# A change to a kernel

A Trainium2 kernel in raw Bass for eight cores. Each change is traced through the code before it is run; then its result is given, and at the end why.

## The inputs

From the reference program:

~~~python
kernel_name = 'mk_seq_postln_d1_jaxref_2048_f8dc83'
def setup_inputs(seed: int = 0):
    np.random.seed(seed)
    _w = jnp.asarray
    def _L0_attn_setup():
        import jax, jax.numpy as jnp
        import numpy as np
        H = 16
        QK_NOPE = 128
        QK_ROPE = 64
        QK_HEAD = 192
        V_HEAD = 128
        KV_LORA = 512
        Q_LORA = 1536
        HIDDEN = 2048
        ROPE_THETA = 500000.0
        EPS = 1e-06
        def _rms_norm(x, w, eps=EPS):
            var = jnp.mean(x * x, axis=-1, keepdims=True)
            return w * (x * jax.lax.rsqrt(var + eps))
        def _rotate_half(x):
            d = x.shape[-1] // 2
            return jnp.concatenate([-x[..., d:], x[..., :d]], axis=-1)
        def _rope_cos_sin(T, dim, theta, dtype):
            inv_freq = 1.0 / theta ** (jnp.arange(0, dim, 2, dtype=jnp.float32) / dim)
            t = jnp.arange(T, dtype=jnp.float32)
            freqs = jnp.outer(t, inv_freq)
            emb = jnp.concatenate([freqs, freqs], axis=-1)
            return (jnp.cos(emb).astype(dtype), jnp.sin(emb).astype(dtype))
        def _apply_rope_interleave(q, k, cos, sin):
            def deint(x):
                return jnp.concatenate([x[..., 0::2], x[..., 1::2]], axis=-1)
            q, k = (deint(q), deint(k))
            cos = cos[None, None]
            sin = sin[None, None]
            q_e = q * cos + _rotate_half(q) * sin
            k_e = k * cos + _rotate_half(k) * sin
            return (q_e, k_e)
        key = jax.random.key(seed)
        ks = jax.random.split(key, 8)
        s = 0.02
        B, T = (2, 2048)
        return {'x': jax.random.normal(ks[0], (B, T, HIDDEN), jnp.float32), 'q_a_w': jax.random.normal(ks[1], (HIDDEN, Q_LORA), jnp.float32) * s, 'q_a_ln_w': jnp.ones((Q_LORA,), jnp.float32), 'q_b_w': jax.random.normal(ks[2], (Q_LORA, H * QK_HEAD), jnp.float32) * s, 'kv_a_w': jax.random.normal(ks[3], (HIDDEN, KV_LORA + QK_ROPE), jnp.float32) * s, 'kv_a_ln_w': jnp.ones((KV_LORA,), jnp.float32), 'kv_b_w': jax.random.normal(ks[4], (KV_LORA, H * (QK_NOPE + V_HEAD)), jnp.float32) * s, 'o_w': jax.random.normal(ks[5], (H * V_HEAD, HIDDEN), jnp.float32) * s}
    _L0_attn_in = _L0_attn_setup()
    def _L0_ffn_setup():
        import jax, jax.numpy as jnp
        import numpy as np
        B, T, D, F, E, K = (2, 1024, 2048, 768, 16, 2)
        key = jax.random.key(seed)
        k0, k1, k2, k3, k4 = jax.random.split(key, 5)
        scale = 0.02
        return {'x': jax.random.normal(k0, (B, T, D), dtype=jnp.float32), 'router_w': jax.random.normal(k1, (D, E), dtype=jnp.float32) * scale, 'gate_w': jax.random.normal(k2, (E, D, F), dtype=jnp.float32) * scale, 'up_w': jax.random.normal(k3, (E, D, F), dtype=jnp.float32) * scale, 'down_w': jax.random.normal(k4, (E, F, D), dtype=jnp.float32) * scale}
    _L0_ffn_in = _L0_ffn_setup()
    _d = {
        "L0_attn_x": _L0_attn_in["x"],
        "L0_attn_q_a_w": _L0_attn_in["q_a_w"],
        "L0_attn_q_a_ln_w": _L0_attn_in["q_a_ln_w"],
        "L0_attn_q_b_w": _L0_attn_in["q_b_w"],
        "L0_attn_kv_a_w": _L0_attn_in["kv_a_w"],
        "L0_attn_kv_a_ln_w": _L0_attn_in["kv_a_ln_w"],
        "L0_attn_kv_b_w": _L0_attn_in["kv_b_w"],
        "L0_attn_o_w": _L0_attn_in["o_w"],
        "L0_ffn_router_w": _L0_ffn_in["router_w"],
        "L0_ffn_gate_w": _L0_ffn_in["gate_w"],
        "L0_ffn_up_w": _L0_ffn_in["up_w"],
        "L0_ffn_down_w": _L0_ffn_in["down_w"],
    }
    _x0 = _d["L0_attn_x"]
    _d["L0_attn_x"] = jax.random.normal(jax.random.fold_in(jax.random.key(seed), 1), (8, 2048, 2048), dtype=_x0.dtype)
    del _x0
    return _d
~~~

## The kernel

This version passes the check below. Parts that the changes do not touch are left out, as marked.

~~~python
import contextlib
import numpy as np
import ml_dtypes
import concourse.bass as bass
import concourse.mybir as mybir
from concourse.alu_op_type import AluOpType as ALU
from concourse.bass_utils import run_bass_kernel_spmd
F32 = mybir.dt.float32
BF16 = mybir.dt.bfloat16
U32 = mybir.dt.uint32
AF = mybir.ActivationFunctionType
AX = mybir.AxisListType
H = 16
KV_LORA = 512
Q_LORA = 1536
D = 2048
E = 16
FF = 768
T = 2048
# ... lines 20 to 31 left out
NPR = H // 2
NTT = T // 512
NRT = T // 128
def _deint():
    return np.concatenate([np.arange(0, 64, 2), np.arange(1, 64, 2)])
def host_prep(inputs):
    d = {}
    cols = np.arange(H * 192).reshape(H, 192)
    qbp = np.concatenate([cols[:, :128].reshape(-1),
                          cols[:, 128:][:, _deint()].reshape(-1)])
    cols = np.arange(H * 256).reshape(H, 256)
# ... lines 43 to 108 left out
def fence(eng, inst, sem, n):
    inst.then_inc(sem, 1)
    eng.wait_ge(sem, n)
# ... lines 112 to 116 left out
        return nc.dram_tensor(name, shape, dt, kind="ExternalInput").ap()
    def dscr(name, shape, dt):
        return nc.dram_tensor(name, shape, dt, kind="Internal").ap()
    C.x = din("x", [T, D], F32)
    C.qa_w = din("qa_w", [NQAC, 128, NDC * 128], F32)
    C.pair_w = din("pair_w", [NPR, 128, NQAC * 384 + NKVC * 512], F32)
    C.kva_w = din("kva_w", [128, 5 * 2048], F32)
    C.o_w = din("o_w", [4, 128, NDC * 512], F32)
    C.r_w = din("r_w", [128, NDC * E], F32)
    C.gate_w = din("gate_w", [E, NFF, 128, NDC * 128], F32)
    C.up_w = din("up_w", [E, NFF, 128, NDC * 128], F32)
    C.down_w = din("down_w", [E, 4, 128, NFF * 512], F32)
    C.qa_ln = din("qa_ln", [128, NQAC], F32)
    C.kva_ln = din("kva_ln", [128, NKVC], F32)
    C.c_cos = din("c_cos", [128, T], F32)
    C.c_sin = din("c_sin", [128, T], F32)
    C.c_mask = din("c_mask", [128, 128], BF16)
    C.c_half = din("c_half", [128, 256], BF16)
    C.c_ident_bf = din("c_ident_bf", [128, 128], BF16)
    C.c_ones_bf = din("c_ones_bf", [128, 128], BF16)
    C.c_ltri = din("c_ltri", [128, 128], BF16)
    C.c_erow = din("c_erow", [128, E], F32)
    C.d_ow = dscr("d_ow", [4, 128, NDC * 512], BF16)
    C.d_ot = dscr("d_ot", [NTT, 128, H * 512], BF16)
    C.d_y1bf = dscr("d_y1bf", [T, D], BF16)
    C.d_expout = dscr("d_expout", [E * CAP + 128, D], BF16)
    C.out = nc.dram_tensor("out", [T, D], F32, kind="ExternalOutput").ap()
def stage_front(nc, C, st):
    sb = lambda n, s, dt: st.enter_context(nc.sbuf_tensor(n, s, dt))
    ps = lambda n, s, dt: st.enter_context(nc.psum_tensor(n, s, dt))
# ... lines 147 to 150 left out
    sqb = sb("f_sqb", [128, 2, 512], BF16)
    rstd = sb("f_rstd", [128, 2, 512], F32)
# ... lines 153 to 162 left out
    sem = lambda n: C.semaphore(nc, "f_" + n)
# ... lines 164 to 167 left out
    s_tr, s_te, s_mm, s_ev, s_sq, s_st = (sem("transposed"), sem("transposed_ev"), sem("group"), sem("group_ev"),
# ... lines 169 to 175 left out
    with nc.Block() as blk:
        @blk.sync
        def _(sy):
            for dst, src in [(C.ident_bf, C.c_ident_bf), (C.ones_bf, C.c_ones_bf), (C.half_t, C.c_half), (C.mask_t, C.c_mask),
                             (C.qa_ln_t, C.qa_ln), (C.kva_ln_t, C.kva_ln)]:
                sy.dma_start(dst[:], src[:]).then_inc(s_id if dst is C.ident_bf else s_cst, 16)
            for tt in range(NTT):
                if tt:
                    sy.wait_ge(s_rb, tt)
                sy.dma_start(cs[:, 0, :], C.c_cos[:, tt * 512:(tt + 1) * 512]).then_inc(s_cs, 16)
                sy.dma_start(cs[:, 1, :], C.c_sin[:, tt * 512:(tt + 1) * 512]).then_inc(s_cs, 16)
                sy.wait_ge(s_ev, tt * NG + ROPE + 1)
                rotate_half(sy, rtm, rp32, s_ro)
        @blk.gpsimd
        def _(gp):
# ... lines 191 to 215 left out
        def _(te):
# ... lines 217 to 227 left out
            def stat(tt, i):
# ... lines 229 to 236 left out
                te.wait_ge(s_sq, n + 1)
# ... lines 238 to 254 left out
            for tt in range(NTT):
                te.wait_ge(s_te, 8 * (tt + 1))
                for i in range(NG):
# ... lines 258 to 262 left out
                    if i == 8:
# ... lines 264 to 266 left out
                        te.matmul(p_r[:], C.half_t[:, 0:128], sqr[:], start=True, stop=True).then_inc(s_pk, 1)
# ... lines 268 to 272 left out
        def _(se):
            def root(p, n, k, width, s_done, c):
                se.wait_ge(s_st, n)
                fence(se, se.activation(rstd[:, k, :], p[:], AF.Ln, scale=1.0 / width, bias=C.eps_rms[:]), s_ln, c)
                se.activation(rstd[:, k, :], rstd[:, k, :], AF.Exp, scale=-0.5).then_inc(s_done, 1)
# ... lines 278 to 302 left out
            se.wait_ge(s_nq, NTT - 1)
            root(p_q, 16 * NTT, 1, Q_LORA, s_rq, 2 * NTT)
        @blk.vector
        def _(ve):
# ... lines 307 to 328 left out
            for tt in range(NTT):
                t0 = tt * 512
                for i in range(NG):
                    if i != ROPE:
# ... lines 333 to 337 left out
                        ve.tensor_tensor(sqb[:, n % 2, :], C.B[:, c:c + 512], C.B[:, c:c + 512],
                                         ALU.mult).then_inc(s_sq, 1)
# ... lines 340 to 344 left out
                    if i == 6:
# ... lines 346 to 353 left out
                        ve.tensor_tensor(sqr[:], rpb[:], rpb[:], ALU.mult).then_inc(s_s6, 1)
                    if i == 9:
                        ve.wait_ge(s_pk, tt + 1)
                        ve.tensor_reduce(krm[:, tt:tt + 1], p_r[:], AX.X, ALU.max).then_inc(s_k2, 1)
# ... lines 358 to 363 left out
            for f in range(NQAC):
                norm_q(NTT - 1, f)
            ve.wait_ge(s_k2, NTT)
            ve.tensor_reduce(C.krmax[:], krm[:], AX.X, ALU.max)
class Fence:
    def __init__(self, eng, sem):
        self.eng, self.sem, self.n = eng, sem, 0
    def __call__(self, inst):
# ... lines 372 to 379 stand in the diff
NU = 4 * len(UNITS)
STEPS = [(q, hh, kt) for q in range(NTT) for hh in range(2) for kt in range(4 * q + 4)]
NS = len(STEPS)
LAST = [i for i, (q, hh, kt) in enumerate(STEPS) if kt == 4 * q + 3]
TOTAL = sum(LENGTH[UNITS[u % 12][0]] for u in range(NU))
FILL = [sum(LENGTH[UNITS[w % 12][0]] for w in range(u)) * (NS - 6) // TOTAL for u in range(NU)]
def units_at(p, s):
    if p + 1 >= NPR:
        return []
    return [u for u in range(NU) if FILL[u] == s]
def ots_at(p, s):
    r = [(p, i) for i in range(8) if LAST[i] + 3 == s]
# ... lines 392 to 414 stand in the diff
    WQR, WKN, WKV, WP = NQAC * 256, NQAC * 384, NQAC * 384 + NKVC * 256, NQAC * 384 + NKVC * 512
    VW = 132
# ... lines 417 to 421 left out
    qr = [sb("qr0", [128, T], BF16), sb("qr1", [128, T], BF16)]
    v = [sb("v0", [128, 2, NRT, VW], BF16), sb("v1", [128, 2, NRT, VW], BF16)]
# ... lines 424 to 432 stand in the diff
    rz = sb("rz", [128, 4], F32)
    ob = sb("ob", [128, 2 * 512], BF16)
    ot = sb("ot", [128, 4 * 512], BF16)
    p_s = [ps("p_s%d" % i, [128, 512], F32) for i in range(2)]
# ... lines 437 to 453 stand in the diff
            def load(n):
                if n >= 2:
                    gp.wait_ge(s_gm, 28 * (n - 1))
                gp.dma_start(pw[n % 2][:, 0:WP], C.pair_w[n]).then_inc(s_w[n % 2], 16)
            load(1)
            gp.dma_start(C.rwt[:], C.r_w[:]).then_inc(C.s_rw, 16)
            for n in range(NPR):
                for tt in range(4):
                    tb = slice(tt * 512, tt * 512 + 512)
                    for u in UNITS:
                        if u not in SQUARE:
                            continue
                        k = SQUARE[u]
# ... lines 467 to 474 stand in the diff
                        else:
                            gp.wait_ge(s_gf, n * 28 + tt * 7 + GROUP[u] + 1)
                            src = kT[n % 2][:, hb] if u[0] == "K" else qT[n % 2][:, hb]
                        gp.tensor_tensor(d, src, src, ALU.mult).then_inc(s_sq, 1)
                if n + 2 < NPR:
                    load(n + 2)
                if n < 4:
                    gp.dma_start(C.d_ow[n], C.o_w[n]).then_inc(s_oc[n], 16)
            for dc in range(4):
                gp.wait_ge(s_oc[dc], 16)
            gp.wait_ge(s_gm, 28 * NPR)
            for dc in range(4):
                gp.dma_start(C.B[:, dc * 8192:(dc + 1) * 8192], C.d_ow[dc]).then_inc(C.s_ow[dc], 16)
        @blk.tensor
        def _(te):
            def unit(n, u):
                kind, hh = UNITS[u % 12]
                tt = u // 12
                w, t0 = pw[n % 2], tt * 512
                if (kind, hh) in GROUP:
                    g = n * 28 + tt * 7 + GROUP[kind, hh]
# ... lines 496 to 515 left out
                    else:
                        for r in range(2):
                            t1 = KVN + t0 + hh * 256 + r * 128
# ... lines 519 to 521 left out
                                              start=(c == 0), stop=(c == NKVC - 1))
                    m.then_inc(s_gm, 1)
# ... lines 524 to 545 stand in the diff
                    te.wait_ge(s_gf, 28 * (p + 1))
                    te.wait_ge(s_rr, 4 * (p + 1))
# ... lines 548 to 552 left out
                te.matmul(out, kT[p % 2][:, hh * T + kt * 128: hh * T + (kt + 1) * 128],
# ... lines 554 to 560 left out
            def av(g):
                p, (q, hh, kt) = g // NS, STEPS[g % NS]
                te.wait_ge(s_ex, g + 1)
                k = p * 8 + 2 * q + hh
                if kt == 0 and k:
                    te.wait_ge(s_n, 2 * k - 1)
                for b in range(max(kt - 4 * q, 0), 4):
                    m = te.matmul(p_a[(2 * k + b // 2) % 3][:, b % 2, :], eT[:, (g % 4) * 512 + b * 128:(g % 4) * 512 + (b + 1) * 128],
                                  v[p % 2][:, hh, kt, 0:129], start=(kt == 0 and b % 2 == 0),
# ... lines 570 to 585 stand in the diff
                for s in range(NS):
                    g = p * NS + s
                    for o in ots_at(p, s):
# ... lines 589 to 594 stand in the diff
            out_transposed(NPR - 1, 7)
        @blk.scalar
# ... lines 597 to 603 stand in the diff
            bound(0)
            for g in range(NPR * NS):
                p, (q, hh, kt) = g // NS, STEPS[g % NS]
                if g % NS == NS - 1 and p + 1 < NPR:
                    bound(p + 1)
                se.wait_ge(s_s, g + 1)
                if g >= 4:
                    se.wait_ge(s_av, g - 3)
                j = max(kt - 4 * q, 0) * 128
                se.activation(eT[:, (g % 4) * 512 + j:(g % 4 + 1) * 512], p_s[g % 2][:, j:512], AF.Exp,
                              bias=mneg[:, (p % 2) * 2 + hh:(p % 2) * 2 + hh + 1]).then_inc(s_ex, 1)
        @blk.vector
        def _(ve):
            step = Fence(ve, s_b)
            def unit(n, u):
                kind, hh = UNITS[u % 12]
                tt = u // 12
                t0 = tt * 512
                if u == 0 and n >= 2:
                    ve.wait_ge(s_av, NS * (n - 1))
                if (kind, hh) in GROUP:
# ... lines 625 to 628 left out
                    if kind == "R":
                        i = ve.tensor_scalar(r32[:], pg[:], SCALE, None, ALU.mult)
                    elif kind == "Q":
                        i = ve.tensor_scalar(qT[n % 2][:, hb], pg[:], SCALE, None, ALU.mult)
                    elif kind == "K":
                        i = ve.tensor_copy(kT[n % 2][:, hb], pg[:])
                    else:
                        k0 = tt * 4 + hh * 2
# ... lines 637 to 644 stand in the diff
                    ve.tensor_tensor(rtmp[:], rtmp[:], sinT[:, t0:t0 + 512], ALU.mult)
# ... lines 646 to 668 stand in the diff
                ve.wait_ge(s_z, 2 * k + b + 1)
                o = (i % 2) * 512 + b * 256
                ve.tensor_tensor(ob[:, o:o + 256].rearrange("p (a d) -> p a d", a=2), pa[:, :, 0:128],
# ... lines 672 to 685 stand in the diff
                    q, hh, kt = STEPS[s]
                    for o in ots_at(p, s):
# ... lines 688 to 693 stand in the diff
            out_transposed(NPR - 1, 7)
        @blk.sync
        def _(sy):
            for tt in range(NTT):
                tb = slice(tt * 512, (tt + 1) * 512)
# ... lines 699 to 702 left out
            def rows_moved(n, u):
                tt = u // 12
                if UNITS[u % 12][0] == "R":
                    if n * 4 + tt:
                        sy.wait_ge(s_rr, n * 4 + tt)
# ... lines 708 to 714 stand in the diff
                if (p, i) == (NPR - 1, 1):
                    sy.wait_ge(s_oo[0], 16 * (2 * p + 1))
                    sy.wait_ge(s_oo[1], 16 * (2 * p + 1))
                    sy.wait_ge(s_av, p * NS)
                    sy.dma_start(C.KQ0[:], C.d_ot[0]).then_inc(C.s_ot[0], 16)
            for u in range(NU):
                rows_moved(0, u)
            for p in range(NPR):
# ... lines 723 to 728 left out
            for i in range(4):
                sy.wait_ge(s_oo[i], 16 * NPR * 2)
NG = 4
def load_gu(C, gp, i):
    e, f = i // NFF, i % NFF
    gp.dma_start(C.gu[:, i % NG, 0:D], C.gate_w[e, f]).then_inc(C.s_gu[i % NG], 16)
    gp.dma_start(C.gu[:, i % NG, D:2 * D], C.up_w[e, f]).then_inc(C.s_gu[i % NG], 16)
def stage_oproj(nc, C, st):
    sb = lambda n, s, dt: st.enter_context(nc.sbuf_tensor(n, s, dt))
    ps = lambda n, s, dt: st.enter_context(nc.psum_tensor(n, s, dt))
# ... lines 739 to 743 left out
    bst = sb("bst", [128, 4, 6], F32)
    mv = sb("mv", [128, 2], F32)
    rstd = sb("rstd", [128, 1], F32)
    sd = sb("sd", [128, 1], F32)
# ... lines 748 to 766 left out
    p_o = [ps("p_o%d" % i, [128, 512], F32) for i in range(4)]
# ... lines 768 to 771 left out
    sem = lambda n: C.semaphore(nc, "op_" + n)
    s_iota, s_ls = sem("iota"), sem("listed")
    s_ot, s_xr = C.s_ot, [sem("x%d" % i) for i in range(3)]
    s_op, s_or, s_ag, s_rs, s_y1 = sem("oproj"), sem("resid"), sem("stats"), sem("rstd"), sem("y1")
# ... lines 776 to 778 left out
    s_sg, s_v, s_sd = sem("sigmoid"), sem("ve_step"), sem("std")
    with nc.Block() as blk:
        @blk.sync
        def _(sy):
            for rt in range(2):
                sy.dma_start(xr[:, rt, :], C.x[rt * 128:(rt + 1) * 128, :]).then_inc(s_xr[rt], 16)
            sy.dma_start(otq[1][:], C.d_ot[1]).then_inc(s_ot[1], 16)
            for rt in range(NRT):
                if rt + 2 < NRT:
                    if rt >= 1:
                        sy.wait_ge(s_y1, rt)
                    r = rt + 2
                    sy.dma_start(xr[:, r % 3, :], C.x[r * 128:(r + 1) * 128, :]).then_inc(s_xr[r % 3], 16)
                sy.wait_ge(s_y1, rt + 1)
                sy.dma_start(C.d_y1bf[rt * 128:(rt + 1) * 128, :], y1[:, rt % 3, :]).then_inc(s_ys[rt % 3], 16)
                if rt in (3, 7):
                    q = rt // 4 + 2
                    sy.wait_ge(s_op, 4 * (rt + 1))
                    sy.dma_start(otq[q % 2][:], C.d_ot[q]).then_inc(s_ot[q % 2], 16)
            for i in range(3):
                sy.wait_ge(s_ys[i], 16 * ((NRT - i + 2) // 3))
        @blk.gpsimd
        def _(gp):
            gp.iota(pcol[:], [[0, 1]], base=0, channel_multiplier=1,
                    allow_small_or_imprecise_dtypes=True).then_inc(s_iota, 1)
            gp.iota(row_n[:], [[1, 128]], base=1, channel_multiplier=0,
                    allow_small_or_imprecise_dtypes=True).then_inc(s_iota, 1)
            gp.iota(col_n[:], [[1, E * 4]], base=0, channel_multiplier=0,
                    allow_small_or_imprecise_dtypes=True).then_inc(s_iota, 1)
            for i in range(NG):
                load_gu(C, gp, i)
            gp.dma_start(C.dw0[:].rearrange("p (s w) -> p s w", s=4),
                         C.down_w[0].rearrange("s p w -> p s w")).then_inc(C.s_dw[0], 16)
        @blk.tensor
        def _(te):
# ... lines 814 to 839 left out
            def slots(rt):
# ... lines 841 to 844 left out
                te.matmul(p_c, C.ones_bf[:], isum[:, rt % 3, :], start=False, stop=True).then_inc(s_sl, 1)
            def lists(rt):
                te.wait_ge(s_au, rt + 1)
                for k in range(2):
                    m = te.matmul(p_g[:], ohl[:, rt % 2, k, :], ohh[:, rt % 2, k, :], start=(rt == 0 and k == 0),
                                  stop=(rt == NRT - 1 and k == 1))
                m.then_inc(s_ls, 1)
            te.wait_ge(C.s_rc, 32)
            te.wait_ge(C.s_rw, 16)
            for rt in range(NRT):
                if rt % 4 == 0:
                    te.wait_ge(s_ot[rt // 4 % 2], 16 * (rt // 8 + 1))
                for dc in range(4):
                    if rt == 0:
                        te.wait_ge(C.s_ow[dc], 16)
                    oproj(rt, dc)
                    if dc == 1 and rt >= 1:
                        transposed(rt - 1, 0)
                    if dc == 2 and rt >= 1:
                        transposed(rt - 1, 1)
                    if dc == 2 and rt >= 2:
# ... lines 866 to 877 stand in the diff
            lists(NRT - 1)
        @blk.scalar
        def _(se):
            for rt in range(NRT + 1):
                for g in range(2 if rt else 0):
                    i = rt * 2 - 2 + g
                    se.wait_ge(s_yt, i + 1)
                    if rt >= 3 and g == 0:
                        se.wait_ge(s_lg, rt - 2)
                    se.activation(y1T[:, (rt - 1) % 2, g * 1024:(g + 1) * 1024], p_t[i % 2][:].rearrange("p c t -> p (c t)"),
                                  AF.Copy).then_inc(s_ye, 1)
                if rt < NRT:
                    se.wait_ge(s_ag, rt + 1)
                    se.activation(sd[:], mv[:, 1:2], AF.Sqrt, bias=C.eps_ln[:]).then_inc(s_sd, 1)
            se.wait_ge(s_in, NRT)
            se.activation(wsig[:], dm[:], AF.Sigmoid).then_inc(s_sg, 1)
        @blk.vector
        def _(ve):
            step = Fence(ve, s_v)
            def norm(rt):
                x3 = xr[:, rt % 3, :]
                ve.wait_ge(s_xr[rt % 3], 16 * (rt // 3 + 1))
                for dc in range(4):
                    b = x3[:, dc * 512:(dc + 1) * 512]
                    ve.wait_ge(s_op, rt * 4 + dc + 1)
# ... lines 903 to 905 left out
                ve.bn_aggr(mv[:], bst[:]).then_inc(s_ag, 1)
                ve.wait_ge(s_sd, rt + 1)
# ... lines 908 to 911 left out
                ve.tensor_scalar(y1[:, rt % 3, :], x3, mv[:, 0:1], rstd[:], ALU.subtract,
                                 op1=ALU.mult).then_inc(s_y1, 1)
            def choose(rt):
# ... lines 915 to 925 left out
                ve.tensor_tensor(isum[:, (rt + 1) % 3, :], isum[:, rt % 3, :], ind[:, rt % 3, :],
                                 ALU.add).then_inc(s_in, 1)
# ... lines 928 to 963 left out
            ve.wait_ge(s_ls, NRT)
# ... lines 965 to 968 left out
            tw = C.tw[:].rearrange("p (r k) -> p r k", k=2)
            ve.tensor_copy(tw[:, :, 0], wsig[:])
            ve.tensor_scalar(tw[:, :, 1], wsig[:], -1.0, 1.0, ALU.mult, op1=ALU.add)
def stage_moe(nc, C, st):
    sb = lambda n, s, dt: st.enter_context(nc.sbuf_tensor(n, s, dt))
    ps = lambda n, s, dt: st.enter_context(nc.psum_tensor(n, s, dt))
# ... lines 975 to 985 left out
    sem = lambda n: C.semaphore(nc, "mo_" + n)
# ... lines 987 to 994 left out
    with nc.Block() as blk:
        @blk.sync
        def _(sy):
            for n in range(E * 4):
                sy.wait_ge(s_de, 4 * n + 4)
                sy.dma_start(C.d_expout[n * 128:(n + 1) * 128, :], stg[:, n % 3, :]).then_inc(s_st[n % 3], 16)
            for k in range(3):
                sy.wait_ge(s_st[k], 16 * ((E * 4 - k + 2) // 3))
        @blk.gpsimd
        def _(gp):
# ... lines 1005 to 1032 left out
        def _(te):
# ... lines 1034 to 1082 left out
        def _(se):
            def evacuated(e, k):
                if e >= E:
                    return
                b, half = k // 2, k % 2
                n = e * 8 + k
                se.wait_ge(s_xt, n + 1)
                if k == 0 and e >= 2:
                    se.wait_ge(s_u, (e - 1) * NFF)
                se.activation(xT[:, e % 2, half * 8:half * 8 + 8, b * 128:(b + 1) * 128], pt[n % 2][:],
                              AF.Copy).then_inc(s_xe[n % 2], 1)
            se.activation(sgb[:, 0, 0:1], C.eps_ln[:], AF.Silu)
            for k in range(0, 8, 2):
                evacuated(0, k)
            for e in range(E):
                for f in range(NFF):
                    i = e * NFF + f
                    se.wait_ge(s_g, i + 1)
                    if i >= 2:
                        se.wait_ge(s_h, i - 1)
                    se.activation(sgb[:, f % 2, :], pg[f % 2][:], AF.Silu).then_inc(s_si, 1)
                    for k in AFTER[f]:
                        evacuated(e + 1, k)
        @blk.vector
        def _(ve):
            ve.memset(zrow[:], 0.0).then_inc(s_zr, 1)
            for k in range(1, 8, 2):
                ve.wait_ge(s_xt, k + 1)
                ve.tensor_copy(xT[:, 0, 8:16, k // 2 * 128:(k // 2 + 1) * 128], pt[1][:]).then_inc(s_xe[1], 1)
            for e in range(E):
                for f in range(NFF):
                    i = e * NFF + f
                    ve.wait_ge(s_si, i + 1)
                    ve.wait_ge(s_u, i + 1)
                    if e >= 2 and f == 0:
                        ve.wait_ge(s_d, (e - 1) * 16)
                    ve.tensor_tensor(hT[:, e % 2, f, :], sgb[:, f % 2, :], pu[f % 2][:], ALU.mult).then_inc(s_h, 1)
                for m4 in range(4):
                    n = e * 4 + m4
                    if n >= 3:
                        ve.wait_ge(s_st[n % 3], 16 * (n // 3))
                    for ds in range(4):
                        ve.wait_ge(s_d, 4 * n + ds + 1)
# ... lines 1126 to 1149 stand in the diff
        def _(gp):
            gp.reg_mov(breg_e, E * CAP + 127)
# ... lines 1152 to 1158 stand in the diff
                                          bounds_check=breg_e, oob_is_err=False).then_inc(s_r[p], 16)
        @blk.sync
# ... lines 1161 to 1213 stand in the diff
    declare(nc, C)
    with contextlib.ExitStack() as st:
        sb = lambda n, s, dt: st.enter_context(nc.sbuf_tensor(n, s, dt))
        C.ident_bf = sb("ident_bf", [128, 128], BF16)
        C.ones_bf = sb("ones_bf", [128, 128], BF16)
        C.mask_t = sb("mask_t", [128, 128], BF16)
        C.half_t = sb("half_t", [128, 256], BF16)
        C.qa_ln_t = sb("qa_ln_t", [128, NQAC], F32)
        C.kva_ln_t = sb("kva_ln_t", [128, NKVC], F32)
        C.st_sum, C.st_sumsq = sb("st_sum", [128, 1], F32), sb("st_sumsq", [128, 1], F32)
        C.st_mu, C.st_var = sb("st_mu", [128, 1], F32), sb("st_var", [128, 1], F32)
        C.st_tmp, C.st_rstd = sb("st_tmp", [128, 1], F32), sb("st_rstd", [128, 1], F32)
        C.eps_rms, C.eps_ln = sb("eps_rms", [128, 1], F32), sb("eps_ln", [128, 1], F32)
        C.rwt = sb("rwt", [128, NDC * E], BF16)
        C.ltri_t = sb("ltri_t", [128, 128], BF16)
        C.erow_t = sb("erow_t", [128, E], F32)
        C.gidx = sb("gidx", [128, E * 4], U32)
        C.krmax = sb("krmax", [128, 1], F32)
        C.tsrc = sb("tsrc", [128, 2 * NRT], U32)
        C.tw = sb("tw", [128, 2 * NRT], F32)
        late = contextlib.ExitStack()
        with contextlib.ExitStack() as mid:
            C.B = mid.enter_context(nc.sbuf_tensor("B", [128, 16 * T], BF16))
            with contextlib.ExitStack() as inner:
# ... lines 1238 to 1246 left out
                C.s_ot = [C.semaphore(nc, "ot%d" % i) for i in range(2)]
# ... lines 1248 to 1273 left out
~~~

## The check

Each version is built for the chip and then run in the instruction-level simulator with its race detector on. The run must end, and the outputs must be finite and agree with the reference within bounds. A version can fail by a data race, a semaphore race, a deadlock, NaN or inf, wrong values, a read of memory that it has not written, or a refusal by the build. The simulator fills memory that was never written with NaN and refuses most reads of bytes that still belong to an earlier tile. The race detector takes semaphore waits and drains, with what follows from them, as order. Queue order serves between TensorE's matmuls and transposes, except in the row-tile case below; on another engine it does not order a compute instruction's write after an earlier compute instruction's read, whatever the distance. It also counts as data races, when nothing orders them, two engines on one PSUM bank and 32-partition quadrant, reads included; two matmuls from different row tiles of one tiling mode into one bank and quadrant; and two Pool instructions in which different Q7 cores both read or both write the same 16 partitions, the cores being counted from each operand's start partition. A wait on an engine's compute instruction covers its earlier compute instructions. Most reads of SBUF or PSUM bytes last written under another tensor's name are refused, padding included.

## Change 1, to the kernel above

~~~diff
--- before.py
+++ after.py
@@ -372,8 +372,8 @@
         self.n += 1
         inst.then_inc(self.sem, 1)
         self.eng.wait_ge(self.sem, self.n)
-UNITS = [("K", 0), ("K", 1), ("R", 0), ("Q", 0), ("KN", 0), ("RR", 0), ("KN", 1), ("Q", 1), ("V", 0), ("V", 1),
-         ("QN", 0), ("QN", 1)]
+UNITS = [("K", 0), ("K", 1), ("R", 0), ("KN", 0), ("Q", 0), ("RR", 0), ("KN", 1), ("Q", 1), ("V", 0), ("QN", 0),
+         ("V", 1), ("QN", 1)]
 GROUP = {("K", 0): 0, ("K", 1): 1, ("R", 0): 2, ("Q", 0): 3, ("Q", 1): 4, ("V", 0): 5, ("V", 1): 6}
 SQUARE = {("K", 0): 0, ("K", 1): 1, ("Q", 0): 2, ("RR", 0): 3, ("Q", 1): 4}
 LENGTH = {"R": 12, "Q": 12, "K": 4, "V": 4, "RR": 0, "KN": 1, "QN": 2}
@@ -392,23 +392,6 @@
     if p and s == LAST[7] + 3 - NS:
         r = [(p - 1, 7)] + r
     return r
-def misc_counts():
-    m, t = 0, {}
-    for u in range(NU):
-        if UNITS[u % 12][0] in ("KN", "QN"):
-            t["u", 0, u] = m
-            m += 1
-    for p in range(NPR):
-        for s in range(NS):
-            for o in ots_at(p, s):
-                t["o", o[0], o[1]] = m
-                m += 1
-            for u in units_at(p, s):
-                if UNITS[u % 12][0] in ("KN", "QN"):
-                    t["u", p + 1, u] = m
-                    m += 1
-    t["o", NPR - 1, 7] = m
-    return t
 def stage_attention(nc, C, st):
     sb = lambda n, s, dt: st.enter_context(nc.sbuf_tensor(n, s, dt))
     ps = lambda n, s, dt: st.enter_context(nc.psum_tensor(n, s, dt))
@@ -424,9 +407,10 @@
     sq = sb("sq", [128, 10 * 512], BF16)
     r32 = sb("r32", [128, 512], F32)
     rtmp = sb("rtmp", [128, 512], F32)
-    kmx = sb("kmx", [128, 2, NTT], F32)
-    qmx = sb("qmx", [128, 2, NTT], F32)
-    bnd = sb("bnd", [128, 6], F32)
+    mx4 = sb("mx4", [128, 4], BF16)
+    mx1 = sb("mx1", [4, 1], F32)
+    mxd = sb("mxd", [4, 4], BF16)
+    bnd = sb("bnd", [128, 4], F32)
     root = sb("root", [128, 2], F32)
     mneg = sb("mneg", [128, 4], F32)
     eT = sb("eT", [128, 4 * 512], BF16)
@@ -437,17 +421,20 @@
     p_a = [ps("p_a%d" % i, [128, 2, 129], F32) for i in range(3)]
     p_g = [ps("p_g0", [128, 512], F32), ps("p_g1", [128, 512], F32)]
     p_m = ps("p_m", [128, 512], F32)
+    p_sum, p_row, p_all = p_m[:, 0:128], p_m[0:4, 128:192].bitcast(BF16), p_m[:, 192:196]
+    p_o = p_m[:, 256:512].bitcast(BF16)
     sem = lambda n: C.semaphore(nc, "at_" + n)
     s_cs = [sem("cos_sin%d" % i) for i in range(NTT)]
     s_w = [C.s_w[0], C.s_w[1]]
     s_gm, s_gf, s_sh = sem("group"), sem("group_read"), sem("rows_moved")
-    s_ms, s_mf = sem("shared"), sem("shared_read")
+    s_ms, s_mf = sem("out_transposed"), sem("out_read")
+    s_q2, s_mx, s_mr, s_md, s_ma = (sem("squares_summed"), sem("largest"), sem("largest_row"), sem("largest_diag"),
+                                    sem("largest_all"))
     s_rm, s_rr, s_sq, s_b = sem("rope_mul"), sem("rope"), sem("squared"), sem("bound_step")
     s_b2, s_bl = sem("bound_square"), sem("bound_root")
     s_s, s_ex, s_av, s_z, s_n = sem("scores"), sem("exp"), sem("av"), sem("z"), sem("normed")
     s_oo = [sem("out%d" % i) for i in range(4)]
     s_oc = [sem("ow_cast%d" % i) for i in range(4)]
-    misc = misc_counts()
     with nc.Block() as blk:
         @blk.gpsimd
         def _(gp):
@@ -467,8 +454,7 @@
                         d = sq[:, ((tt % 2) * 5 + k) * 512:((tt % 2) * 5 + k + 1) * 512]
                         hb = slice(u[1] * T + tt * 512, u[1] * T + tt * 512 + 512)
                         if k == 0 and n * 4 + tt >= 2:
-                            n_, t_ = (n * 4 + tt - 2) // 4, (n * 4 + tt - 2) % 4
-                            gp.wait_ge(s_ms, misc["u", n_, t_ * 12 + 11] + 1)
+                            gp.wait_ge(s_q2, n * 4 + tt - 1)
                         if u[0] == "RR":
                             gp.wait_ge(s_rr, n * 4 + tt + 1)
                             src = qr[n % 2][:, tb]
@@ -524,22 +510,29 @@
                     return
                 if kind == "RR":
                     return
-                k = misc["u", n, u]
-                if k:
-                    te.wait_ge(s_mf, k)
-                a = (tt % 2) * 5
                 q0 = n * 20 + tt * 5
-                sqt = lambda i: sq[:, (a + i) * 512:(a + i + 1) * 512]
-                if kind == "KN":
-                    i = SQUARE["K", hh]
-                    te.wait_ge(s_sq, q0 + i + 1)
-                    m = te.matmul(p_m[:], C.ones_bf[:], sqt(i), start=True, stop=True)
-                else:
-                    i = SQUARE["Q", hh]
-                    te.wait_ge(s_sq, q0 + max(i, SQUARE["RR", 0]) + 1)
-                    te.matmul(p_m[:], C.ones_bf[:], sqt(i), start=True, stop=False)
-                    m = te.matmul(p_m[:], C.half_t[:, hh * 128:(hh + 1) * 128], sqt(SQUARE["RR", 0]), start=False, stop=True)
-                m.then_inc(s_ms, 1)
+                i = SQUARE["K" if kind == "KN" else "Q", hh]
+                j = (n % 2) * 64 + (0 if kind == "KN" else 32) + hh * 16 + tt * 4
+                sqb = lambda i, b: sq[:, ((tt % 2) * 5 + i) * 512 + b * 128:((tt % 2) * 5 + i) * 512 + (b + 1) * 128]
+                te.wait_ge(s_sq, q0 + (i if kind == "KN" else max(i, SQUARE["RR", 0])) + 1)
+                if n >= 2 and tt == 0:
+                    te.wait_ge(s_mx, n - 1)
+                for b in range(4):
+                    m = te.matmul(p_sum[:, j + b:j + b + 1], sqb(i, b), C.ones_bf[:, 0:1], start=True,
+                                  stop=(kind == "KN"), skip_group_check=True)
+                    if kind == "QN":
+                        m = te.matmul(p_sum[:, j + b:j + b + 1], sqb(SQUARE["RR", 0], b),
+                                      C.half_t[:, hh * 128:hh * 128 + 1], start=False, stop=True,
+                                      skip_group_check=True)
+                if (kind, hh) == ("QN", 1):
+                    m.then_inc(s_q2, 1)
+            def largest_row(n):
+                te.wait_ge(s_mx, n + 1)
+                te.transpose(p_row, mx4[:], C.ident_bf[:]).then_inc(s_mr, 1)
+            def largest_all(n):
+                te.wait_ge(s_md, n + 1)
+                te.matmul(p_all, C.ones_bf[0:4, :], mxd[:], start=True, stop=True,
+                          skip_group_check=True).then_inc(s_ma, 1)
             def scores(g):
                 p, (q, hh, kt) = g // NS, STEPS[g % NS]
                 if g % NS == 0:
@@ -570,16 +563,18 @@
                                   stop=(kt == 4 * q + b), skip_group_check=True)
                 m.then_inc(s_av, 1)
             def out_transposed(p, i):
-                k = misc["o", p, i]
-                te.wait_ge(s_mf, k)
-                te.wait_ge(s_n, 2 * (p * 8 + i) + 2)
+                k = p * 8 + i
+                te.wait_ge(s_n, 2 * k + 2)
+                if k:
+                    te.wait_ge(s_mf, k)
                 o = (i % 2) * 512
                 for b in range(4):
-                    m = te.matmul(p_m[:, b * 128:(b + 1) * 128], ob[:, o + b * 128: o + (b + 1) * 128],
-                                  C.ident_bf[:], start=True, stop=True, skip_group_check=True)
+                    m = te.transpose(p_o[:, b * 128:(b + 1) * 128], ob[:, o + b * 128: o + (b + 1) * 128], C.ident_bf[:])
                 m.then_inc(s_ms, 1)
             for u in range(NU):
                 unit(0, u)
+            largest_row(0)
+            largest_all(0)
             scores(0)
             scores(1)
             for p in range(NPR):
@@ -589,6 +584,10 @@
                         out_transposed(*o)
                     for u in units_at(p, s):
                         unit(p + 1, u)
+                    if s == NS - 4 and p + 1 < NPR:
+                        largest_row(p + 1)
+                    if s == NS - 3 and p + 1 < NPR:
+                        largest_all(p + 1)
                     if g + 2 < NPR * NS:
                         scores(g + 2)
                     av(g)
@@ -597,7 +596,7 @@
         def _(se):
             def bound(n):
                 se.wait_ge(s_b2, n + 1)
-                fence(se, se.activation(root[:], bnd[:, 4:6], AF.Ln), s_bl, 3 * n + 1)
+                fence(se, se.activation(root[:], bnd[:, 2:4], AF.Ln), s_bl, 3 * n + 1)
                 fence(se, se.activation(root[:], root[:], AF.Exp, scale=0.5), s_bl, 3 * n + 2)
                 fence(se, se.activation(mneg[:, (n % 2) * 2:(n % 2) * 2 + 2], root[:], AF.Copy, scale=-1.0),
                       s_bl, 3 * n + 3)
@@ -637,8 +636,7 @@
                         i = ve.tensor_copy(v[n % 2][:, :, k0:k0 + 2, 0:128].rearrange("p h r d -> p r h d"),
                                            pg[:].rearrange("p (r h d) -> p r h d", r=2, h=2))
                     i.then_inc(s_gf, 1)
-                    return
-                if kind == "RR":
+                elif kind == "RR":
                     if n == 0:
                         ve.wait_ge(s_cs[tt], 32)
                     ve.wait_ge(s_sh, 64 * (n * 4 + tt + 1))
@@ -646,23 +644,27 @@
                     ve.tensor_tensor(r32[:], r32[:], cosT[:, t0:t0 + 512], ALU.mult).then_inc(s_rm, 1)
                     ve.wait_ge(s_rm, n * 4 + tt + 1)
                     ve.tensor_tensor(qr[n % 2][:, t0:t0 + 512], r32[:], rtmp[:], ALU.add).then_inc(s_rr, 1)
-                else:
-                    k = misc["u", n, u]
-                    ve.wait_ge(s_ms, k + 1)
-                    mx = kmx if kind == "KN" else qmx
-                    ve.tensor_reduce(mx[:, hh, tt:tt + 1], p_m[:], AX.X, ALU.max).then_inc(s_mf, 1)
-                    if u == NU - 1:
-                        ve.wait_ge(s_mf, k + 1)
-                        if n:
-                            ve.wait_ge(s_bl, 3 * n)
-                        ve.tensor_reduce(bnd[:, 0:2], kmx[:], AX.X, ALU.max)
-                        step(ve.tensor_reduce(bnd[:, 2:4], qmx[:], AX.X, ALU.max))
-                        step(ve.tensor_scalar(bnd[:, 0:2], bnd[:, 0:2], C.krmax[:], None, ALU.add))
-                        ve.tensor_tensor(bnd[:, 4:6], bnd[:, 0:2], bnd[:, 2:4], ALU.mult).then_inc(s_b2, 1)
+            def largest(n):
+                ve.wait_ge(s_q2, 4 * (n + 1))
+                if n:
+                    ve.wait_ge(s_mr, n)
+                j = (n % 2) * 64
+                ve.tensor_reduce(mx4[:], p_sum[:, j:j + 64].rearrange("p (a b) -> p a b", a=4), AX.X,
+                                 ALU.max).then_inc(s_mx, 1)
+            def largest_diag(n):
+                ve.wait_ge(s_mr, n + 1)
+                step(ve.tensor_reduce(mx1[:], p_row, AX.X, ALU.max))
+                ve.tensor_scalar(mxd[:], C.ident_bf[0:4, 0:4], mx1[:], None, ALU.mult).then_inc(s_md, 1)
+            def bound(n):
+                ve.wait_ge(s_ma, n + 1)
+                if n:
+                    ve.wait_ge(s_bl, 3 * n)
+                step(ve.tensor_scalar(bnd[:, 0:2], p_all[:, 0:2], C.krmax[:], None, ALU.add))
+                ve.tensor_tensor(bnd[:, 2:4], bnd[:, 0:2], p_all[:, 2:4], ALU.mult).then_inc(s_b2, 1)
             def normed(p, i, b):
                 k = p * 8 + i
                 if b == 0 and k >= 2:
-                    ve.wait_ge(s_ms, misc["o", (k - 2) // 8, (k - 2) % 8] + 1)
+                    ve.wait_ge(s_ms, k - 1)
                 z = rz[:, b * 2:b * 2 + 2]
                 pa = p_a[(2 * k + b) % 3]
                 ve.reciprocal(z, pa[:, :, 128:129].rearrange("p a o -> p (a o)")).then_inc(s_z, 1)
@@ -672,14 +674,17 @@
                                  z.unsqueeze(2).to_broadcast([128, 2, 128]), ALU.mult).then_inc(s_n, 1)
             def out_transposed(p, i):
                 k = p * 8 + i
-                ve.wait_ge(s_ms, misc["o", p, i] + 1)
+                ve.wait_ge(s_ms, k + 1)
                 if k >= 4:
                     ve.wait_ge(s_oo[i % 4], 16 * (k // 4))
-                ve.tensor_copy(ot[:, (i % 4) * 512:(i % 4 + 1) * 512], p_m[:]).then_inc(s_mf, 1)
+                ve.tensor_copy(ot[:, (i % 4) * 512:(i % 4 + 1) * 512], p_o).then_inc(s_mf, 1)
             for vv in v:
                 ve.memset(vv[:, :, :, 128:129], 1.0)
             for u in range(NU):
                 unit(0, u)
+            largest(0)
+            largest_diag(0)
+            bound(0)
             for p in range(NPR):
                 for s in range(NS):
                     g = p * NS + s
@@ -688,6 +693,12 @@
                         out_transposed(*o)
                     for u in units_at(p, s):
                         unit(p + 1, u)
+                    if s == NS - 5 and p + 1 < NPR:
+                        largest(p + 1)
+                    if s == NS - 4 and p + 1 < NPR:
+                        largest_diag(p + 1)
+                    if s == NS - 3 and p + 1 < NPR:
+                        bound(p + 1)
                     if kt - 4 * q in (1, 3):
                         ve.wait_ge(s_av, g + 1)
                         normed(p, 2 * q + hh, (kt - 4 * q) // 2)
@@ -708,7 +719,7 @@
                     sy.wait_ge(s_gf, n * 28 + tt * 7 + GROUP["R", 0] + 1)
                     rotate_half(sy, rtmp, r32, s_sh)
             def stored(p, i):
-                sy.wait_ge(s_mf, misc["o", p, i] + 1)
+                sy.wait_ge(s_mf, p * 8 + i + 1)
                 h = 2 * p + i % 2
                 sy.dma_start(C.d_ot[i // 2, :, h * 512:(h + 1) * 512],
                              ot[:, (i % 4) * 512:(i % 4 + 1) * 512]).then_inc(s_oo[i % 4], 16)
@@ -866,12 +877,13 @@
                         slots(rt - 2)
                     if dc == 3 and rt >= 1:
                         logits(rt - 1)
-                    if dc == 0 and rt >= 3:
-                        lists(rt - 3)
+                    if dc == 0 and rt >= 4:
+                        lists(rt - 4)
             transposed(NRT - 1, 0)
             transposed(NRT - 1, 1)
             slots(NRT - 2)
             logits(NRT - 1)
+            lists(NRT - 4)
             lists(NRT - 3)
             slots(NRT - 1)
             lists(NRT - 2)
@@ -1126,24 +1138,29 @@
                         ve.tensor_copy(stg[:, n % 3, ds * 512:(ds + 1) * 512], pd[ds % 2][:]).then_inc(s_de, 1)
 def stage_combine(nc, C, st):
     sb = lambda n, s, dt: st.enter_context(nc.sbuf_tensor(n, s, dt))
-    NB = 3
+    ps = lambda n, s, dt: st.enter_context(nc.psum_tensor(n, s, dt))
+    NB, NO = 6, 3
     ra = sb("ra", [128, NB, D], BF16)
     rb = sb("rb", [128, NB, D], BF16)
     y1r = sb("y1r", [128, NB, D], BF16)
-    acc = sb("acc", [128, NB, D], F32)
-    y2 = sb("y2", [128, NB, D], F32)
+    y2 = sb("y2", [128, NO, D], F32)
+    wres = sb("wres", [128, 2 * NRT], F32)
+    wbf = sb("wbf", [128, 2 * NRT], BF16)
+    wp = sb("wp", [128, 3, 2 * NRT], F32)
+    dg = sb("dg", [128, 2, 6, 128], BF16)
     bst = sb("c_bst", [128, 4, 6], F32)
-    mv = sb("c_mv", [128, NB, 2], F32)
+    mv = sb("c_mv", [128, 2, 2], F32)
     sd = sb("c_sd", [128, 1], F32)
-    rstd = sb("c_rstd", [128, NB], F32)
-    nmr = sb("c_nmr", [128, NB], F32)
+    rstd = sb("c_rstd", [128, 2], F32)
+    nmr = sb("c_nmr", [128, 2], F32)
+    p_y = [[ps("c_y%d_%d" % (k, j), [128, 512], F32) for j in range(4)] for k in range(2)]
     sem = lambda n: C.semaphore(nc, "co_" + n)
     s_a = [sem("rowA%d" % i) for i in range(NB)]
     s_b = [sem("rowB%d" % i) for i in range(NB)]
     s_y = [sem("y1_%d" % i) for i in range(NB)]
-    s_o = [sem("out%d" % i) for i in range(NB)]
-    s_m1, s_m2, s_ag, s_sd, s_rs, s_y2, s_v = (sem("mix"), sem("acc"), sem("stats"), sem("std"), sem("rstd"),
-                                               sem("y2"), sem("ve_step"))
+    s_o = [sem("out%d" % i) for i in range(NO)]
+    s_dg, s_m, s_ag, s_sd, s_rs, s_y2, s_v = (sem("diagonals"), sem("sums"), sem("stats"), sem("std"), sem("rstd"),
+                                              sem("y2"), sem("ve_step"))
     breg_e = nc.gpsimd.alloc_register()
     with nc.Block() as blk:
         @blk.gpsimd
@@ -1152,7 +1169,7 @@
             for rt in range(NRT):
                 p = rt % NB
                 if rt >= NB:
-                    gp.wait_ge(s_m2, rt - NB + 1)
+                    gp.wait_ge(s_m, 4 * (rt - NB + 1))
                 for k, (row, s_r) in enumerate(((ra, s_a), (rb, s_b))):
                     gp.indirect_dma_start(row[:, p, :], None, C.d_expout[:],
                                           bass.IndirectOffsetOnAxis(ap=C.tsrc[:, rt * 2 + k:rt * 2 + k + 1], axis=0),
@@ -1161,53 +1178,81 @@
         def _(sy):
             def load(rt):
                 if rt >= NB:
-                    sy.wait_ge(s_m1, rt - NB + 1)
+                    sy.wait_ge(s_m, 4 * (rt - NB + 1))
                 sy.dma_start(y1r[:, rt % NB, :], C.d_y1bf[rt * 128:(rt + 1) * 128, :]).then_inc(s_y[rt % NB], 16)
-            load(0)
-            load(1)
+            for rt in range(NB - 1):
+                load(rt)
             for rt in range(NRT):
-                if rt + 2 < NRT:
-                    load(rt + 2)
-                sy.wait_ge(s_y2, rt + 1)
-                sy.dma_start(C.out[rt * 128:(rt + 1) * 128, :], y2[:, rt % NB, :]).then_inc(s_o[rt % NB], 16)
-            for p in range(NB):
-                sy.wait_ge(s_o[p], 16 * ((NRT - p + NB - 1) // NB))
+                if rt + NB - 1 < NRT:
+                    load(rt + NB - 1)
+                for j in range(2):
+                    sy.wait_ge(s_y2, 4 * rt + 2 * j + 2)
+                    sy.dma_start(C.out[rt * 128:(rt + 1) * 128, j * 1024:(j + 1) * 1024],
+                                 y2[:, rt % NO, j * 1024:(j + 1) * 1024]).then_inc(s_o[rt % NO], 16)
+            for p in range(NO):
+                sy.wait_ge(s_o[p], 32 * ((NRT - p + NO - 1) // NO))
+        @blk.tensor
+        def _(te):
+            for rt in range(NRT):
+                p, n = rt % NB, rt // NB + 1
+                te.wait_ge(s_dg, rt + 1)
+                te.wait_ge(s_y[p], 16 * n)
+                te.wait_ge(s_a[p], 16 * n)
+                te.wait_ge(s_b[p], 16 * n)
+                for j in range(4):
+                    if rt >= 2:
+                        te.wait_ge(s_y2, 4 * (rt - 2) + j + 1)
+                    out, cols = p_y[rt % 2][j][:], slice(j * 512, (j + 1) * 512)
+                    te.matmul(out, C.ident_bf[:], y1r[:, p, cols], start=True, stop=False)
+                    for i in range(6):
+                        row = (ra, rb)[i // 3]
+                        m = te.matmul(out, dg[:, rt % 2, i, :], row[:, p, cols], start=False, stop=(i == 5))
+                    m.then_inc(s_m, 1)
         @blk.vector
         def _(ve):
             step = Fence(ve, s_v)
+            def diagonals(rt):
+                if rt >= 2:
+                    ve.wait_ge(s_m, 4 * (rt - 1))
+                for i in range(6):
+                    k = rt * 2 + i // 3
+                    m = ve.tensor_scalar(dg[:, rt % 2, i, :], C.ident_bf[:], wp[:, i % 3, k:k + 1], None, ALU.mult)
+                m.then_inc(s_dg, 1)
+            step(ve.tensor_copy(wbf[:], C.tw[:]))
+            step(ve.tensor_copy(wp[:, 0, :], wbf[:]))
+            step(ve.tensor_tensor(wres[:], C.tw[:], wp[:, 0, :], ALU.subtract))
+            step(ve.tensor_copy(wbf[:], wres[:]))
+            step(ve.tensor_copy(wp[:, 1, :], wbf[:]))
+            step(ve.tensor_tensor(wp[:, 2, :], wres[:], wp[:, 1, :], ALU.subtract))
+            diagonals(0)
+            diagonals(1)
             for rt in range(NRT):
-                p = rt % NB
-                n = rt // NB + 1
-                ve.wait_ge(s_a[p], 16 * n)
-                ve.wait_ge(s_y[p], 16 * n)
-                if rt >= NB:
-                    ve.wait_ge(s_y2, rt - NB + 1)
-                fence(ve, ve.scalar_tensor_tensor(acc[:, p, :], ra[:, p, :], C.tw[:, rt * 2:rt * 2 + 1], y1r[:, p, :],
-                                                  ALU.mult, ALU.add), s_m1, rt + 1)
-                ve.wait_ge(s_b[p], 16 * n)
-                fence(ve, ve.scalar_tensor_tensor(acc[:, p, :], rb[:, p, :], C.tw[:, rt * 2 + 1:rt * 2 + 2],
-                                                  acc[:, p, :], ALU.mult, ALU.add), s_m2, rt + 1)
+                q = rt % 2
                 for j in range(4):
-                    i = ve.bn_stats(bst[:, j, :], acc[:, p, j * 512:(j + 1) * 512])
+                    ve.wait_ge(s_m, 4 * rt + j + 1)
+                    i = ve.bn_stats(bst[:, j, :], p_y[q][j][:])
                 step(i)
-                ve.bn_aggr(mv[:, p, :], bst[:]).then_inc(s_ag, 1)
+                ve.bn_aggr(mv[:, q, :], bst[:]).then_inc(s_ag, 1)
+                if rt + 2 < NRT:
+                    diagonals(rt + 2)
                 ve.wait_ge(s_sd, rt + 1)
-                step(ve.reciprocal(rstd[:, p:p + 1], sd[:]))
-                ve.scalar_tensor_tensor(nmr[:, p:p + 1], mv[:, p, 0:1], -1.0, rstd[:, p:p + 1], ALU.mult,
+                step(ve.reciprocal(rstd[:, q:q + 1], sd[:]))
+                ve.scalar_tensor_tensor(nmr[:, q:q + 1], mv[:, q, 0:1], -1.0, rstd[:, q:q + 1], ALU.mult,
                                         ALU.mult).then_inc(s_rs, 1)
         @blk.scalar
         def _(se):
             for rt in range(NRT):
-                p = rt % NB
+                q = rt % 2
                 se.wait_ge(s_ag, rt + 1)
                 if rt:
                     se.wait_ge(s_rs, rt)
-                se.activation(sd[:], mv[:, p, 1:2], AF.Sqrt, bias=C.eps_ln[:]).then_inc(s_sd, 1)
+                se.activation(sd[:], mv[:, q, 1:2], AF.Sqrt, bias=C.eps_ln[:]).then_inc(s_sd, 1)
                 se.wait_ge(s_rs, rt + 1)
-                if rt >= NB:
-                    se.wait_ge(s_o[p], 16 * (rt // NB))
-                se.activation(y2[:, p, :], acc[:, p, :], AF.Identity, scale=rstd[:, p:p + 1],
-                              bias=nmr[:, p:p + 1]).then_inc(s_y2, 1)
+                if rt >= NO:
+                    se.wait_ge(s_o[rt % NO], 32 * (rt // NO))
+                for j in range(4):
+                    se.activation(y2[:, rt % NO, j * 512:(j + 1) * 512], p_y[q][j][:], AF.Identity,
+                                  scale=rstd[:, q:q + 1], bias=nmr[:, q:q + 1]).then_inc(s_y2, 1)
 def build():
     nc = bass.Bass("TRN2", target_bir_lowering=False)
     C = Ctx()
~~~

### Trace

1. The hunks in order.
 - `UNITS`: KN0 moves before Q0 and QN0 before V1.
 - `misc_counts` is removed, and with it the single running count over all uses of `p_m`.
 - SBUF in attention: `kmx` and `qmx` go; `mx4`, `mx1`, `mxd` come; `bnd` shrinks to 4 columns.
 - PSUM: the one bank `p_m` is split into `p_sum`, `p_row`, `p_all` and `p_o`. Semaphores `s_q2, s_mx, s_mr, s_md, s_ma` are new; `s_ms/s_mf` now count only output transposes.
 - GpSimd: the reuse wait on `sq` moves to `s_q2`.
 - TensorE: KN/QN become one-column matmuls; `largest_row` and `largest_all` are new; `out_transposed` uses transposes into `p_o`.
 - ScalarE: `bound` reads `bnd[:, 2:4]`.
 - VectorE: `largest`, `largest_diag`, `bound` are new; KN/QN have no VectorE part.
 - Sync: `stored` waits for `p * 8 + i + 1`.
 - O-projection: `lists` runs one trip later.
 - Combine: the weighted sum moves to TensorE, with `dg`, `p_y`, six row buffers and three output buffers.

2. `UNITS` and the schedule. The lengths of one group of 12 are 4, 4, 12, 1, 12, 0, 1, 12, 4, 2, 4, 2, which add up to 58, so `TOTAL` is 232. NS is 2·(4+8+12+16) = 80, so `FILL[u] = cum * 74 // 232`. For tt = 0 the cumulative lengths 0, 4, 8, 20, 21, 33, 33, 34, 46, 50, 52, 56 give steps 0, 1, 2, 6, 6, 10, 10, 10, 14, 15, 16, 17. So KN0 is at step 6 and KN1 at step 10. For tt = 3 KN1 has cum 207, step 66; QN1 has cum 230, step 73. `LAST` is 3, 7, 15, 23, 35, 47, 63, 79, so `ots_at` gives 6, 10, 18, 26, 38, 50, 66, and step 2 of the next pair. Output transposes and KN units share steps 6, 10 and 66.

3. The layout of `p_m`. It is [128, 512] F32, 2 KiB per partition, one bank. `p_sum` holds fp32 columns 0 to 127, `p_row` 128 to 191 on partitions 0 to 3, `p_all` 192 to 195, `p_o` 256 to 511. The bytes do not overlap: `p_o` as bf16 is 512 columns in 1 KiB, and `p_row` is 128 bf16 columns. The bank is nevertheless one, and the Trainium skill's PSUM page says two engines on one bank and quadrant collide even at disjoint columns.

4. `has_written` in that bank. Each `start=True` clears the whole bank's bits. In QN the matmul with `start=True` and the one with `start=False` on the same column are neighbours on TensorE, which keeps matmul order, so no other start falls between them. KN, `p_all` and the transposes do not accumulate. Data survives a clear, so the sums stay readable. This closes.

5. Do VectorE reads of `p_sum`, `p_row` and `p_all` meet TensorE writes? `largest` waits `s_q2 >= 4 * (n + 1)`, which the last QN1 increments; at p = 0 it reads at VectorE's step 75, after units end at 73. `largest_row` waits `s_mx`, so it follows the reduction. `largest_all` waits `s_md`, incremented after `p_row` was reduced. `bound` waits `s_ma`; the next TensorE use of the bank is `out_transposed` at step 2, which waits `s_n` from a later VectorE instruction. These close.

6. Does the VectorE read of `p_o` meet a TensorE write? At step 6 TensorE runs `out_transposed(p, 0)`: wait `s_n >= 2 * k + 2`, wait `s_mf >= k`, four transposes, `m.then_inc(s_ms, 1)`. VectorE then waits `s_ms >= k + 1` and runs `ve.tensor_copy(ot[...], p_o).then_inc(s_mf, 1)`. Next on TensorE in the same step comes `unit(p + 1, u)` with KN0.

7. The waits of that KN0, in full: `te.wait_ge(s_sq, q0 + (i ...) + 1)` and, if `n >= 2 and tt == 0`, `te.wait_ge(s_mx, n - 1)`. For n = 1, tt = 0, the first is `s_sq >= 21`: the GpSimd square of K0. That square waits for `s_gf >= 29`, which VectorE raises when it evacuates K0, a unit issued at step 0. Neither wait covers VectorE's copy of `p_o` at step 6. `s_mx >= n - 1` is older still. The old code had `te.wait_ge(s_mf, k)` here, with k counting output transposes too; that wait went with `misc_counts`.

8. Could an earlier TensorE wait carry the order? Between `out_transposed` and `unit` in the loop nothing is issued but these. Everything TensorE waited on before was satisfied before the transposes were issued, while the copy starts only after their completion. So the four matmuls into `p_sum[:, j + b:j + b + 1]` with j = 64 and VectorE's read of `p_o` touch the same bank, all four quadrants, with no order in either direction. The `s_mf` wait closes only the next output transpose against the copy.

9. The same pair recurs: at step 10 `out_transposed(p, 1)` precedes KN1, and at step 66 `out_transposed(p, 6)` precedes KN1 of tt = 3. The pair at p = 0, step 6 is met first.

10. The other uses. GpSimd's `s_q2 >= n * 4 + tt - 1` releases the `sq` half of tt − 2, since QN1 is the last reader of a tt and TensorE completes in order. `mx4` is rewritten after `s_mr >= n`. `mx1` and `mxd` are rewritten a pair later, after `s_ma` was met by `bound`. The bf16 rounding of the largest sums only shifts the softmax bound, which divides out.

11. O-projection. `lists(rt - 4)` in the loop runs to NRT − 5, and the tail runs NRT − 4, −3, −2, −1: each once. The accumulator reuse in `ohl`, indexed `rt % 2`, depends on left-out lines.

12. Combine. `p_y` takes eight banks. `bn_stats` waits per bank for `s_m >= 4 * rt + j + 1`; ScalarE reads after `s_rs`, past `s_ag`; TensorE rewrites a bank after `s_y2 >= 4 * (rt - 2) + j + 1`. `dg` is rewritten after `s_m >= 4 * (rt - 1)`. The weight splits are fenced by `step`. Output buffers wait `32 * (rt // NO)` for two DMAs of 16. These close.

13. Weighing. New operands look legal: bf16 transposes into bf16 PSUM, matmuls of one column, VectorE with one PSUM tensor input or one PSUM input per instruction except `bound`, whose operands are one PSUM and one SBUF. The fault that stands is the shared bank: TensorE's KN0 matmuls at step 6 against VectorE's copy of `p_o`, unordered on every schedule. The forecast is a data race in the form of a PSUM bank conflict.

Verdict before the run: it fails with a data race (chance of passing: 6 in 100).

### Result

The version failed with a data race.

~~~text
PsumBankConflict: PSUM bank conflict (core 0): DVE READ(p_m) and the earlier PE WRITE(p_m) both use PSUM bank 7, partitions 0-31, and nothing orders them: the earlier instruction is PE instruction #1819 and engine DVE is only synchronized with PE instructions through #1815.
Prior Instruction I-3216 :  PE Matmult out=[dt.float32@p_m_set+67:[[512, 128], [1, 1]]] in=[dt.bfloat16@ones_bf_set:[[128, 128], [1, 1]], dt.bfloat16@sq_set+384:[[5120, 128], [1, 128]]] start_tensor_calc=True stop_tensor_calc=True tile_size=(128, 128) tile_position=(0, 0) 
Current Instruction I-13385 : DVE TensorCopy out=[dt.bfloat16@ot_set:[[2048, 128], [1, 512]]] in=[dt.bfloat16@p_m_set+512:[[1024, 128], [1, 512]]]  update:S[at_out_read]++1
~~~

## Trying a fix

Steps 7 and 8 found it: column 67 is `j + b` = 64 + 3 and sq+384 is `b` = 3 of pair 1's KN0, PE #1819; DVE's `p_o` copy is ordered only through #1815. Every KN/QN needs `s_mf` to reach the count of output transposes issued by its step.

~~~diff
--- before.py
+++ after.py
@@ -518,4 +518,6 @@
                 if n >= 2 and tt == 0:
                     te.wait_ge(s_mx, n - 1)
+                if n:
+                    te.wait_ge(s_mf, (n - 1) * 8 + sum(1 for e in LAST if e + 3 <= FILL[u]))
                 for b in range(4):
                     m = te.matmul(p_sum[:, j + b:j + b + 1], sqb(i, b), C.ones_bf[:, 0:1], start=True,
~~~

Each KN or QN of a later pair now follows the last `p_o` copy; the count is 1 at step 6, 2 at step 10 and 7 at step 66. VectorE issues that copy before its units of the same step and needs nothing that TensorE issues later, so no cycle appears. `largest_row`, `largest_all` and `out_transposed` are already ordered. The remaining risk is a hidden fault in later pairs, the moved `lists` or the combine stage. Chance of passing: 80 in 100.

The patched version passed the check.

The patched version passed, so step 6's missing order is restored and no second fault showed; it was not run on a chip. It cures the fault and gives up the overlap of KN/QN matmuls with pending copies. "Every KN/QN needs `s_mf`" is too wide: units of n = 0 precede all output transposes, and KN0 at step 24 was already ordered. The moved `lists` was not tested alone.

## Why change 1 failed

The deciding rule is that two engines on one PSUM bank and quadrant need an order even at disjoint columns; the message applies it, and the Trainium skill's PSUM page measured `PSUM_COLLISION` and wrong read data for such pairs. Before the change `te.wait_ge(s_mf, k)` protected these matmuls, since `s_mf` counted every read of the bank. A run on the chip would be harmed when the two overlap.

The trace in hindsight. Steps 7 and 8 decided it, and their numbers hold: cumulative length 20 gives step 6, with `s_sq >= 21` and `s_gf >= 29`.

Step 5 is false for the prologue: "the next TensorE use of the bank is `out_transposed` at step 2" holds for later passes, but after `bound(0)` it is step 6, as `if p and s == ...` needs p. The close itself survives, since that use also waits `s_n`.

Step 9 lists only shared steps; after the transposes at 26, KN1 at 29 also has no printed wait that covers the copy, and the same holds for KN0 at 43 after the transposes at 38, and for QN0 at 52 and QN1 at 54 after those at 50. KN0 at 24 is ordered after the copy at 18, because its `s_sq` wait follows, through GpSimd's `s_gf` wait, VectorE's evacuation of K0 of tt = 1, which comes after that copy in step 18.

Step 11 rested on left-out lines for `ohl`, which it calls an accumulator though it is an operand of the matmul into `p_g`. The code of steps 11 and 12 ran clean in the patched version, which leaves it alone.

To carry over. When one counter that covered every use of a PSUM bank is split into a counter per kind of use, check that each TensorE write is still ordered, by its own wait or through other waits, with the other engines' accesses to the same bank and quadrant, other slices included.
